# A change to a kernel

A Trainium2 kernel in raw Bass for eight cores. Each change is traced through the code before it is run; then its result is given, and at the end why.

## The inputs

From the reference program:

~~~python
kernel_name = 'mk_seq_preln_d1_jaxref_1024_676e24'
def setup_inputs(seed: int = 0):
    np.random.seed(seed)
    _w = jnp.asarray
    def _L0_attn_setup():
        import jax, jax.numpy as jnp
        import numpy as np
        key = jax.random.key(seed)
        k1, k2, k3 = jax.random.split(key, 3)
        B, S, D, N = (2, 2048, 1024, 16)
        H = D // N
        x = jax.random.normal(k1, (B, S, D), dtype=jnp.float32)
        W_qkv = jax.random.normal(k2, (N, D, 3 * H), dtype=jnp.float32) / np.sqrt(D).astype(np.float32)
        W_out = jax.random.normal(k3, (N, H, D), dtype=jnp.float32) / np.sqrt(D).astype(np.float32)
        return {'x': x, 'W_qkv': W_qkv, 'W_out': W_out}
    _L0_attn_in = _L0_attn_setup()
    def _L0_ffn_setup():
        import jax, jax.numpy as jnp
        import numpy as np
        B, S, D = (4, 2048, 1024)
        N_EXPERTS, EXPERT_SIZE = (16, 256)
        WIDTH = N_EXPERTS * EXPERT_SIZE
        key = jax.random.key(seed)
        k_x, k_w1, k_w2, k_g = jax.random.split(key, 4)
        x = jax.random.normal(k_x, (B, S, D), dtype=jnp.float32)
        w1 = jax.random.normal(k_w1, (D, WIDTH), dtype=jnp.float32) / np.sqrt(D).astype(np.float32)
        b1 = jnp.zeros((WIDTH,), dtype=jnp.float32)
        w2 = jax.random.normal(k_w2, (WIDTH, D), dtype=jnp.float32) / np.sqrt(WIDTH).astype(np.float32)
        b2 = jnp.zeros((D,), dtype=jnp.float32)
        return {'x': x, 'w1': w1, 'b1': b1, 'w2': w2, 'b2': b2}
    _L0_ffn_in = _L0_ffn_setup()
    _d = {
        "L0_attn_x": _L0_attn_in["x"],
        "L0_attn_W_qkv": _L0_attn_in["W_qkv"],
        "L0_attn_W_out": _L0_attn_in["W_out"],
        "L0_ffn_w1": _L0_ffn_in["w1"],
        "L0_ffn_b1": _L0_ffn_in["b1"],
        "L0_ffn_w2": _L0_ffn_in["w2"],
        "L0_ffn_b2": _L0_ffn_in["b2"],
    }
    _x0 = _d["L0_attn_x"]
    _d["L0_attn_x"] = jax.random.normal(jax.random.fold_in(jax.random.key(seed), 1), (8, 2048, 1024), dtype=_x0.dtype)
    del _x0
    return _d
~~~

## The kernel

This version passes the check below.

~~~python
import numpy as np
from contextlib import ExitStack
import concourse.bass as bass
import concourse.mybir as mybir
from concourse.bass_utils import run_bass_kernel_spmd
F32 = mybir.dt.float32
BF16 = mybir.dt.bfloat16
AF = mybir.ActivationFunctionType
ALU = mybir.AluOpType
AP = bass.AP
S = 2048
D = 1024
NH = 16
HD = 64
NPAIR = NH // 2
TC = 16
DC = 8
W1N = 4096
NWW = 32
TF = 512
NG = S // TF
EPS = 1e-5
MASKBIG = 3e38
STEPS = [(qb, j) for qb in range(4) for j in range(4 * qb + 4)]
NST = len(STEPS)
NSTEP = NPAIR * NST
FILL = [8 if j == 0 else 0 if j == 4 * qb + 3 else 1 for qb, j in STEPS]
def step_cols(n):
    pair, si = divmod(n, NST)
    qb, j = STEPS[si]
    qlo = max(128 * j, 512 * qb)
    return pair, qb, j, qlo, 512 * (qb + 1) - qlo, qlo - 512 * qb
def is_last(n):
    qb, j = STEPS[n % NST]
    return j == 4 * qb + 3
def is_diag(n):
    qb, j = STEPS[n % NST]
    return j >= 4 * qb
def diags(n):
    return 16 * (n // NST) + sum(is_diag(i) for i in range(n % NST))
def build_program():
    nc = bass.Bass("TRN2", target_bir_lowering=False)
    x_d = nc.dram_tensor("x", [S, D], F32, kind="ExternalInput")
    wqk_d = nc.dram_tensor("wqk", [NPAIR, 128, DC * 256], F32, kind="ExternalInput")
    wv_d = nc.dram_tensor("wv", [128, DC * D], F32, kind="ExternalInput")
    wout_d = nc.dram_tensor("wout", [NH, HD, D], F32, kind="ExternalInput")
    w1_d = nc.dram_tensor("w1", [D, W1N], F32, kind="ExternalInput")
    b1_d = nc.dram_tensor("b1", [128, NWW], F32, kind="ExternalInput")
    w2_d = nc.dram_tensor("w2", [W1N, D], F32, kind="ExternalInput")
    b2_d = nc.dram_tensor("b2", [1, D], F32, kind="ExternalInput")
    identf_d = nc.dram_tensor("identf", [128, 128], F32, kind="ExternalInput")
    maskd_d = nc.dram_tensor("maskd", [128, 128], F32, kind="ExternalInput")
    y_d = nc.dram_tensor("y", [S, D], F32, kind="ExternalOutput")
    w1b_d = nc.dram_tensor("w1b", [8, 128, DC * 512], BF16, kind="Internal")
    w2b_d = nc.dram_tensor("w2b", [128, NWW * D], BF16, kind="Internal")
    with ExitStack() as ctx:
        def sb(name, shape, dt):
            return ctx.enter_context(nc.sbuf_tensor(name, shape, dt))
        def sem(name):
            return ctx.enter_context(nc.semaphore(name))
        x_sb = sb("x_sb", [128, TC, D], F32)
        lnf_sb = sb("lnf_sb", [128, DC, S], BF16)
        wstage = sb("wstage", [128, 8, 1024], BF16)
        identb = sb("identb_sb", [128, 128], BF16)
        maskd = sb("maskd_sb", [128, 128], BF16)
        b1c_sb = sb("b1c_sb", [128, NWW], F32)
        ones_sb = sb("ones_sb", [128, 128], BF16)
        WB_sb = sb("WB_sb", [128, D], F32)
        WBp_sb = sb("WBp_sb", [128, NPAIR, HD], F32)
        with nc.sbuf_tensor("lntm_sb", [128, 4, D], BF16) as lntm_sb:
            pass
        osc_sb = sb("osc_sb", [128, 2, 1024], F32)
        bst_sb = sb("bst_sb", [128, 2, 12], F32)
        bag_sb = sb("bag_sb", [128, 16, 2], F32)
        rsd_sb = sb("rsd_sb", [128, 16, 2], F32)
        cst_sb = sb("cst_sb", [128, 1], F32)
        actx = ExitStack()
        def asb(name, shape, dt):
            return actx.enter_context(nc.sbuf_tensor(name, shape, dt))
        v_all = asb("v_all", [128, TC, NPAIR, 192], BF16)
        qpair = asb("qpair", [128, 2, S], BF16)
        kpair = asb("kpair", [128, 2, S], BF16)
        p_sb = asb("p_sb", [128, 3, 1024], BF16)
        rec_sb = asb("rec_sb", [128, 512], F32)
        t_sb = asb("t_sb", [128, TC, 128], BF16)
        actx.close()
        w2hi_sb = sb("w2hi_sb", [128, 16, D], BF16)
        h1_sb = sb("h1_sb", [128, NWW, TF], BF16)
        lnf2_sb = sb("lnf2_sb", [128, 2, DC, TF], BF16)
        arena = ctx.enter_context(nc.psum_tensor([128, 8, 512], F32))
        AR = 8 * 512
        def bankap(b, n=512, row0=0, rows=128):
            return AP(arena, row0 * AR + b * 512, [[AR, rows], [1, n]])
        def w2ap(ww, col):
            if ww < 16:
                return AP(lnf_sb, ww * D + col, [[16 * D, 128], [1, 512]])
            return AP(w2hi_sb, (ww - 16) * D + col, [[16 * D, 128], [1, 512]])
        def slotap(s, dims):
            return AP(wstage, s * 1024, [[8 * 1024, 128]] + dims)
        x_in = [sem(f"x_in{i}") for i in range(4)]
        cst_in, mask_in, b1_in = sem("cst_in"), sem("mask_in"), sem("b1_in")
        wout_in = [sem(f"wout_in{i}") for i in range(4)]
        wv_in = [sem(f"wv_in{i}") for i in range(8)]
        wqk_in = [sem(f"wqk_in{i}") for i in range(4)]
        w1_cast, w2_cast = sem("w1_cast"), sem("w2_cast")
        w1b_in = [sem(f"w1b_in{i}") for i in range(2)]
        w2b_in = [sem(f"w2b_in{i}") for i in range(4)]
        b2_in, y_out = sem("b2_in"), sem("y_out")
        pe_wb, pe_tp, pe_v, pe_qk = sem("pe_wb"), sem("pe_tp"), sem("pe_v"), sem("pe_qk")
        pe_s, pe_pv = sem("pe_s"), sem("pe_pv")
        pe_f1, pe_f2 = sem("pe_f1"), sem("pe_f2")
        act_sd, act_lnf, act_v = sem("act_sd"), sem("act_lnf"), sem("act_v")
        act_p, act_rec = sem("act_p"), sem("act_rec")
        dve_init, dve_wb, dve_st = sem("dve_init"), sem("dve_wb"), sem("dve_st")
        dve_rstd, dve_ln, dve_qk = sem("dve_rstd"), sem("dve_ln"), sem("dve_qk")
        dve_oc, dve_t, dve_mask = sem("dve_oc"), sem("dve_t"), sem("dve_mask")
        dve_h1, dve_y = sem("dve_h1"), sem("dve_y")
        pool_b2, pool_ones = sem("pool_b2"), sem("pool_ones")
        def sync(e):
            for q in range(4):
                if q > 0:
                    e.wait_ge(x_in[q - 1], 16)
                e.dma_start(
                    AP(x_sb, q * 4 * D, [[TC * D, 128], [D, 4], [1, D]]),
                    AP(x_d, q * 4 * 128 * D, [[D, 128], [128 * D, 4], [1, D]]),
                ).then_inc(x_in[q], 16)
            e.dma_start(b1c_sb[:, :], b1_d.ap()).then_inc(b1_in, 16)
            def w1_load(n):
                e.dma_start(
                    slotap(4 * (n % 2), [[1, DC * 512]]),
                    AP(w1b_d, (n % 8) * 128 * DC * 512, [[DC * 512, 128], [1, DC * 512]]),
                ).then_inc(w1b_in[n % 2], 16)
            e.wait_ge(w1_cast, 16 * 8)
            for n in range(2):
                e.wait_ge(pe_qk, 48 + 16 * n)
                w1_load(n)
            e.wait_ge(w2_cast, 16 * 8)
            for i in range(4):
                if i == 2:
                    e.wait_ge(pe_pv, NSTEP)
                buf = lnf_sb if i < 2 else w2hi_sb
                e.dma_start(
                    AP(buf, (i % 2) * 8 * D, [[16 * D, 128], [1, 8 * D]]),
                    AP(w2b_d, i * 8 * D, [[NWW * D, 128], [1, 8 * D]]),
                ).then_inc(w2b_in[i], 16)
            for g in range(NG):
                for n in range(8 * g + 2, min(8 * g + 10, 8 * NG)):
                    e.wait_ge(pe_f1, 4 * (n - 2) + 4)
                    w1_load(n)
                for i in range(8 * g, 8 * g + 8):
                    e.wait_ge(dve_y, i + 1)
                    e.dma_start(
                        AP(y_d, (i // 2) * 128 * D + 512 * (i % 2), [[D, 128], [1, 512]]),
                        x_sb[:, i // 2, 512 * (i % 2):512 * (i % 2) + 512],
                    ).then_inc(y_out, 16)
            e.wait_ge(b1_in, 16)
            for i in range(4):
                e.wait_ge(x_in[i], 16)
                e.wait_ge(w2b_in[i], 16)
            for i in range(2):
                e.wait_ge(w1b_in[i], 16 * 16)
            e.wait_ge(y_out, 16 * 8 * NG)
        def gpsimd(e):
            e.dma_start(identb[:, :], identf_d.ap()).then_inc(cst_in, 16)
            e.dma_start(maskd[:, :], maskd_d.ap()).then_inc(mask_in, 16)
            for k in range(4):
                if k == 0:
                    e.wait_ge(x_in[0], 16)
                e.dma_start(
                    slotap(2 * k, [[1024, 2], [1, 1024]]),
                    AP(wout_d, k * 256 * D, [[D, 128], [128 * D, 2], [1, D]]),
                ).then_inc(wout_in[k], 16)
            for dc in range(DC):
                e.wait_ge(pe_wb, dc // 2 + 1)
                e.dma_start(
                    slotap(dc, [[1, D]]), AP(wv_d, dc * D, [[DC * D, 128], [1, D]])
                ).then_inc(wv_in[dc], 16)
            e.memset(
                AP(v_all, 64, [[TC * NPAIR * 192, 128], [192, TC * NPAIR], [1, 64]]), 1.0
            ).then_inc(pool_ones)
            e.wait_ge(dve_wb, 1)
            e.dma_start(WB_sb[:, :], AP(b2_d, 0, [[0, 128], [1, D]])).then_inc(b2_in, 16)
            for n in range(NPAIR):
                if n == 0:
                    e.wait_ge(pe_v, TC)
                if n >= 4:
                    e.wait_ge(pe_qk, 8 * (n - 4) + 8)
                e.dma_start(
                    slotap(2 * (n % 4), [[1, DC * 256]]),
                    AP(wqk_d, n * 128 * DC * 256, [[DC * 256, 128], [1, DC * 256]]),
                ).then_inc(wqk_in[n % 4], 16)
                if n >= 4:
                    for k in range(2 * n - 8, 2 * n - 6):
                        e.dma_start(
                            AP(w1b_d, k * 128 * DC * 512, [[DC * 512, 128], [512, DC], [1, 512]]),
                            AP(w1_d, 512 * k, [[W1N, 128], [128 * W1N, DC], [1, 512]]),
                        ).then_inc(w1_cast, 16)
                        e.dma_start(
                            AP(w2b_d, 4 * k * D, [[NWW * D, 128], [D, 4], [1, D]]),
                            AP(w2_d, 4 * k * 128 * D, [[D, 128], [128 * D, 4], [1, D]]),
                        ).then_inc(w2_cast, 16)
            e.wait_ge(b2_in, 16)
            for c in range(TC):
                e.wait_ge(dve_ln, TC + c + 1)
                e.tensor_add(x_sb[:, c, :], x_sb[:, c, :], WB_sb[:, :]).then_inc(pool_b2)
            e.wait_ge(cst_in, 16)
            e.wait_ge(mask_in, 16)
            e.wait_ge(w1_cast, 16 * 8)
            e.wait_ge(w2_cast, 16 * 8)
            for i in range(4):
                e.wait_ge(wout_in[i], 16)
            for i in range(8):
                e.wait_ge(wv_in[i], 16)
            for i in range(4):
                e.wait_ge(wqk_in[i], 32)
        def tensor(e):
            def transposes(buf, bank):
                for dc in range(DC):
                    mm = e.matmul(
                        AP(arena, bank * 512 + dc * 128, [[AR, 128], [1, 128]]),
                        lntm_sb[:, buf, dc * 128:(dc + 1) * 128], identb[:, :],
                        start=True, stop=True, skip_group_check=True)
                mm.then_inc(pe_tp)
            def v_chunk(c):
                e.wait_ge(act_lnf, c + 1)
                if c == 1:
                    e.wait_ge(dve_wb, 1)
                if c >= 2:
                    e.wait_ge(act_v, c - 1)
                for h in range(2):
                    for dc in range(DC):
                        if c == 0 and h == 0:
                            e.wait_ge(wv_in[dc], 16)
                        mm = e.matmul(
                            bankap(4 + 2 * (c % 2) + h),
                            lnf_sb[:, dc, c * 128:(c + 1) * 128],
                            wstage[:, dc, h * 512:(h + 1) * 512],
                            start=(dc == 0), stop=(dc == DC - 1),
                            skip_group_check=True)
                mm.then_inc(pe_v)
            def qk(pair, m):
                ch, dc = divmod(m, DC)
                g, isk, done = ch // 2, ch % 2, 8 * pair + ch
                if m == 0:
                    e.wait_ge(wqk_in[pair % 4], 16 * (pair // 4 + 1))
                if dc == 0 and done >= 2:
                    e.wait_ge(dve_qk, done - 1)
                mm = e.matmul(
                    bankap(6 + isk),
                    AP(wstage, (pair % 4) * 2048 + dc * 256 + isk * 128,
                       [[8 * 1024, 128], [1, 128]]),
                    lnf_sb[:, dc, g * 512:(g + 1) * 512],
                    start=(dc == 0), stop=(dc == DC - 1), skip_group_check=True)
                if dc == DC - 1:
                    mm.then_inc(pe_qk)
            def score(n):
                pair, qb, j, qlo, w, off = step_cols(n)
                pr, bank = pair % 2, 2 * (n % 2)
                if j == 0:
                    e.wait_ge(dve_qk, 8 * pair + 2 * qb + 2)
                for h in range(2):
                    mm = e.matmul(
                        AP(arena, (bank + h) * 512 + off, [[AR, 128], [1, w]]),
                        kpair[h * 64:(h + 1) * 64, pr, j * 128:(j + 1) * 128],
                        qpair[h * 64:(h + 1) * 64, pr, qlo:qlo + w],
                        start=True, stop=True, skip_group_check=True)
                mm.then_inc(pe_s)
            def pv(n):
                pair, qb, j, _, w, off = step_cols(n)
                if is_diag(n):
                    e.wait_ge(dve_mask, diags(n + 1))
                for h in range(2):
                    mm = e.matmul(
                        AP(arena, (4 + h) * 512 + off, [[AR, 128], [1, w]]),
                        v_all[:, j, pair, 64 * h:64 * h + 128],
                        AP(p_sb, (n % 3) * 1024 + h * 512, [[3 * 1024, 128], [1, w]]),
                        start=(j == 0), stop=(j == 4 * qb + 3), skip_group_check=True)
                mm.then_inc(pe_pv)
            e.wait_ge(dve_init, 1)
            for kc in range(DC):
                if kc % 2 == 0:
                    e.wait_ge(wout_in[kc // 2], 16)
                for h in range(2):
                    mm = e.matmul(
                        bankap(6 + h), ones_sb[:, 0:128],
                        wstage[:, kc, h * 512:(h + 1) * 512],
                        start=(kc == 0), stop=(kc == DC - 1), skip_group_check=True)
                if kc % 2 == 1:
                    mm.then_inc(pe_wb)
            e.wait_ge(cst_in, 16)
            for c in range(TC):
                e.wait_ge(dve_ln, c + 1)
                if c >= 2:
                    e.wait_ge(act_lnf, c - 1)
                transposes(c % 4, 2 * (c % 2))
                if c >= 2:
                    v_chunk(c - 2)
            v_chunk(TC - 2)
            v_chunk(TC - 1)
            e.wait_ge(act_lnf, TC)
            e.wait_ge(act_v, TC)
            for m in range(64):
                qk(0, m)
            score(0)
            score(1)
            e.wait_ge(pool_ones, 1)
            for n in range(NSTEP):
                pair, qb, j, _, _, _ = step_cols(n)
                m = sum(FILL[:n % NST])
                fill = range(m, m + FILL[n % NST]) if pair + 1 < NPAIR else ()
                e.wait_ge(act_p, n + 1)
                if n + 2 < NSTEP:
                    score(n + 2)
                if j == 0:
                    for m in fill:
                        qk(pair + 1, m)
                    if n > 0:
                        e.wait_ge(dve_oc, 2 * (4 * pair + qb))
                pv(n)
                if j > 0:
                    for m in fill:
                        qk(pair + 1, m)
            e.wait_ge(dve_oc, 8 * NPAIR)
            for t in range(4):
                e.wait_ge(dve_ln, TC + t + 1)
                if t >= 2:
                    e.wait_ge(act_lnf, TC + t - 1)
                transposes(t, 4 + 2 * (t % 2))
            for g in range(NG):
                e.wait_ge(act_lnf, TC + 4 * g + 4)
                for ww in range(NWW):
                    n = NWW * g + ww
                    if ww % 4 == 0:
                        e.wait_ge(w1b_in[(n // 4) % 2], 16 * (n // 8 + 1))
                    if n >= 4:
                        e.wait_ge(dve_h1, n - 3)
                    for dc in range(DC):
                        mm = e.matmul(
                            bankap(ww % 4, TF),
                            AP(wstage, 4 * ((n // 4) % 2) * 1024 + dc * 512 + (ww % 4) * 128,
                               [[8 * 1024, 128], [1, 128]]),
                            lnf2_sb[:, g % 2, dc, :],
                            start=(dc == 0), stop=(dc == DC - 1), skip_group_check=True)
                    mm.then_inc(pe_f1)
                    if g + 1 < NG and ww in (16, 18, 20, 22):
                        t = (ww - 16) // 2
                        e.wait_ge(dve_ln, TC + 4 * (g + 1) + t + 1)
                        if t > 0:
                            e.wait_ge(act_lnf, TC + 4 * (g + 1) + t)
                        transposes(t, 4)
                for i in range(8 * g, 8 * g + 8):
                    c2, dh = (i // 2) % 4, i % 2
                    if i >= 2:
                        e.wait_ge(dve_y, i - 1)
                    for ww in range(NWW):
                        if i == 0 and ww % 8 == 0:
                            e.wait_ge(w2b_in[ww // 8], 16)
                        if i == 8 * g and ww >= 28:
                            e.wait_ge(dve_h1, NWW * g + ww + 1)
                        mm = e.matmul(
                            bankap(6 + dh), h1_sb[:, ww, 128 * c2:128 * c2 + 128],
                            w2ap(ww, 512 * dh),
                            start=(ww == 0), stop=(ww == NWW - 1), skip_group_check=True)
                    mm.then_inc(pe_f2)
        def scalar(e):
            def std(k, i0):
                e.wait_ge(dve_st, 4 * k + 4)
                e.activation(
                    AP(rsd_sb, i0 * 2, [[32, 128], [2, 4]]),
                    AP(bag_sb, i0 * 2 + 1, [[32, 128], [2, 4]]),
                    AF.Sqrt, bias=cst_sb[:, 0:1]).then_inc(act_sd)
            def lnf_evict(idx, dst, bank):
                e.wait_ge(pe_tp, idx + 1)
                e.activation(
                    dst, AP(arena, bank * 512, [[AR, 128], [128, 8], [1, 128]]),
                    AF.Identity).then_inc(act_lnf)
            def v_evict(c):
                e.wait_ge(pe_v, c + 1)
                e.activation(
                    AP(v_all, c * NPAIR * 192,
                       [[TC * NPAIR * 192, 128], [192, NPAIR], [128, 2], [1, HD]]),
                    AP(arena, (4 + 2 * (c % 2)) * 512,
                       [[AR, 128], [128, NPAIR], [64, 2], [1, HD]]),
                    AF.Identity).then_inc(act_v)
            e.wait_ge(dve_init, 2)
            std(0, 0)
            for c in range(TC):
                if c % 4 == 0 and c < 12:
                    std(c // 4 + 1, c + 4)
                lnf_evict(c, lnf_sb[:, :, c * 128:c * 128 + 128], 2 * (c % 2))
                if c >= 2:
                    v_evict(c - 2)
            v_evict(TC - 2)
            v_evict(TC - 1)
            def reciprocal(ep):
                e.wait_ge(dve_oc, 2 * ep + 2)
                if ep >= 1:
                    e.wait_ge(dve_t, ep)
                e.activation(rec_sb[0:64, :], osc_sb[64:128, ep % 2, 0:512], AF.Ln)
                e.activation(rec_sb[64:128, :], osc_sb[0:64, ep % 2, 512:1024], AF.Ln)
                e.drain()
                e.activation(rec_sb[:, :], rec_sb[:, :], AF.Exp, scale=-1.0).then_inc(act_rec)
            ep = 0
            for n in range(NSTEP):
                _, _, _, _, w, off = step_cols(n)
                e.wait_ge(pe_s, n + 1)
                if n >= 3:
                    e.wait_ge(pe_pv, n - 2)
                e.activation(
                    AP(p_sb, (n % 3) * 1024, [[3 * 1024, 128], [512, 2], [1, w]]),
                    AP(arena, 2 * (n % 2) * 512 + off, [[AR, 128], [512, 2], [1, w]]),
                    AF.Exp, scale=0.125).then_inc(act_p)
                if n >= 3 and is_last(n - 3):
                    reciprocal(ep)
                    ep += 1
            reciprocal(ep)
            for g in range(NG):
                std(4 + g, 4 * (g % 2))
                for t in range(4):
                    lnf_evict(
                        TC + 4 * g + t, lnf2_sb[:, g % 2, :, t * 128:t * 128 + 128],
                        4 + 2 * (t % 2) if g == 0 else 4)
        def vector(e):
            def stats(src, idx):
                pb = idx % 2
                e.drain()
                e.bn_stats(bst_sb[:, pb, 0:6], x_sb[:, src, 0:512])
                e.bn_stats(bst_sb[:, pb, 6:12], x_sb[:, src, 512:1024])
                e.drain()
                e.bn_aggr(bag_sb[:, idx, :], bst_sb[:, pb, :]).then_inc(dve_st)
            def rstd(k, i0):
                e.drain()
                e.wait_ge(act_sd, k + 1)
                e.reciprocal(
                    AP(rsd_sb, i0 * 2 + 1, [[32, 128], [2, 4]]),
                    AP(rsd_sb, i0 * 2, [[32, 128], [2, 4]])).then_inc(dve_rstd)
            def normalize(k, src, idx, buf, used):
                if used > 0:
                    e.wait_ge(pe_tp, used)
                e.drain()
                e.wait_ge(dve_rstd, k + 1)
                e.tensor_scalar(
                    lntm_sb[:, buf, :], x_sb[:, src, :],
                    bag_sb[:, idx, 0:1], rsd_sb[:, idx, 1:2],
                    op0=ALU.subtract, op1=ALU.mult).then_inc(dve_ln)
            def qk_evict(pair, ch):
                dst = kpair if ch % 2 else qpair
                g = ch // 2
                e.wait_ge(pe_qk, 8 * pair + ch + 1)
                e.tensor_copy(
                    dst[:, pair % 2, g * 512:(g + 1) * 512], bankap(6 + ch % 2)
                ).then_inc(dve_qk)
            def mask(n):
                e.wait_ge(act_p, n + 1)
                p = AP(p_sb, (n % 3) * 1024, [[3 * 1024, 128], [512, 2], [1, 128]])
                e.tensor_tensor(
                    p, p, AP(maskd, 0, [[128, 128], [0, 2], [1, 128]]), op=ALU.min
                ).then_inc(dve_mask)
            def o_copy(n):
                pair, qb, _, _, _, _ = step_cols(n)
                ep = 4 * pair + qb
                e.wait_ge(pe_pv, n + 1)
                for h in range(2):
                    e.tensor_copy(
                        osc_sb[:, ep % 2, h * 512:(h + 1) * 512], bankap(4 + h)
                    ).then_inc(dve_oc)
            def o_finish(ep):
                pair, qb = divmod(ep, 4)
                e.wait_ge(act_rec, ep + 1)
                e.tensor_mul(
                    AP(rec_sb, 0, [[512, 128], [32, 16], [1, 32]]),
                    AP(rec_sb, 0, [[512, 128], [32, 16], [1, 32]]),
                    AP(WBp_sb, pair * HD + 16 * qb, [[NPAIR * HD, 128], [1, 16], [0, 32]]))
                e.drain()
                for h in range(2):
                    for par in range(2):
                        e.tensor_mul(
                            AP(t_sb, par * 64 * TC * 128 + h * 64 + 16 * qb,
                               [[TC * 128, 64], [128, TC], [1, 16]]),
                            AP(osc_sb, h * 64 * 2048 + (ep % 2) * 1024 + h * 512 + par,
                               [[2048, 64], [2, TC], [32, 16]]),
                            AP(rec_sb, h * 64 * 512 + par, [[512, 64], [2, TC], [32, 16]]))
                e.drain()
                xs = AP(x_sb, 128 * pair + 16 * qb, [[TC * D, 128], [D, TC], [64, 2], [1, 16]])
                e.tensor_add(
                    xs, xs,
                    AP(t_sb, 16 * qb, [[TC * 128, 128], [128, TC], [64, 2], [1, 16]]),
                ).then_inc(dve_t)
            e.memset(ones_sb[:, :], 1.0).then_inc(dve_init)
            e.memset(cst_sb[:, 0:1], EPS).then_inc(dve_init)
            e.wait_ge(pe_wb, 4)
            e.tensor_copy(
                WBp_sb[0:64, :, :], AP(arena, 6 * 512, [[AR, 64], [128, NPAIR], [1, HD]]))
            e.tensor_copy(
                WBp_sb[64:128, :, :],
                AP(arena, 64 * AR + 6 * 512 + 64, [[AR, 64], [128, NPAIR], [1, HD]])
            ).then_inc(dve_wb)
            for q in range(5):
                if q < 4:
                    e.wait_ge(x_in[q], 16)
                    for c in range(4 * q, 4 * q + 4):
                        stats(c, c)
                    rstd(q, 4 * q)
                if q > 0:
                    for c in range(4 * q - 4, 4 * q):
                        normalize(q - 1, c, c, c % 4, c - 3)
            for ch in range(8):
                qk_evict(0, ch)
            ep = 0
            e.wait_ge(mask_in, 16)
            for n in range(NSTEP):
                pair, si = divmod(n, NST)
                if is_diag(n):
                    mask(n)
                if n >= 4 and is_last(n - 4):
                    o_finish(ep)
                    ep += 1
                if pair + 1 < NPAIR:
                    for ch in range(sum(FILL[:si]) // DC, sum(FILL[:si + 1]) // DC):
                        qk_evict(pair + 1, ch)
                if is_last(n):
                    o_copy(n)
            e.drain()
            o_finish(ep)
            for t in range(4):
                stats(t, t)
            rstd(4, 0)
            for t in range(4):
                normalize(4, t, t, t, TC)
            e.wait_ge(b1_in, 16)
            for g in range(NG):
                i0 = 4 * ((g + 1) % 2)
                for ww in range(NWW):
                    e.wait_ge(pe_f1, NWW * g + ww + 1)
                    e.tensor_scalar(
                        h1_sb[:, ww, :], bankap(ww % 4, TF), b1c_sb[:, ww:ww + 1], 0.0,
                        op0=ALU.add, op1=ALU.max).then_inc(dve_h1)
                    if g + 1 < NG:
                        if ww in (1, 3, 5, 7):
                            t = ww // 2
                            stats(4 * (g + 1) + t, i0 + t)
                        if ww == 9:
                            rstd(5 + g, i0)
                        if ww in (11, 12, 13, 14):
                            t = ww - 11
                            normalize(5 + g, 4 * (g + 1) + t, i0 + t, t, TC + 4 * g + 4)
                for i in range(8 * g, 8 * g + 8):
                    c, dh = i // 2, i % 2
                    e.wait_ge(pe_f2, i + 1)
                    if dh == 0:
                        e.wait_ge(pool_b2, c + 1)
                    e.tensor_add(
                        x_sb[:, c, 512 * dh:512 * dh + 512], bankap(6 + dh),
                        x_sb[:, c, 512 * dh:512 * dh + 512]).then_inc(dve_y)
        with nc.Block() as block:
            block.sync(sync)
            block.gpsimd(gpsimd)
            block.tensor(tensor)
            block.vector(vector)
            block.scalar(scalar)
    return nc
def kernel(L0_attn_x, L0_attn_W_qkv, L0_attn_W_out, L0_ffn_w1, L0_ffn_b1,
           L0_ffn_w2, L0_ffn_b2):
    x = np.ascontiguousarray(np.asarray(L0_attn_x, dtype=np.float32))
    wqkv = np.ascontiguousarray(np.asarray(L0_attn_W_qkv, dtype=np.float32))
    wqk = np.ascontiguousarray(
        wqkv[:, :, :128].reshape(NPAIR, 2, DC, 128, 2, HD).transpose(0, 3, 2, 4, 1, 5)
    ).reshape(NPAIR, 128, DC * 256)
    wv = np.ascontiguousarray(
        wqkv[:, :, 128:].reshape(NH, DC, 128, HD).transpose(2, 1, 0, 3)
    ).reshape(128, DC * D)
    wout = np.ascontiguousarray(np.asarray(L0_attn_W_out, dtype=np.float32))
    w1 = np.ascontiguousarray(np.asarray(L0_ffn_w1, dtype=np.float32))
    b1 = np.ascontiguousarray(np.asarray(L0_ffn_b1, dtype=np.float32).reshape(NWW, 128).T)
    w2 = np.ascontiguousarray(np.asarray(L0_ffn_w2, dtype=np.float32))
    b2 = np.ascontiguousarray(np.asarray(L0_ffn_b2, dtype=np.float32)).reshape(1, -1)
    identf = np.eye(128, dtype=np.float32)
    maskd = np.triu(np.full((128, 128), MASKBIG, dtype=np.float32))
    nc = build_program()
    in_maps = []
    for b in range(8):
        in_maps.append({
            "x": np.ascontiguousarray(x[b]),
            "wqk": wqk, "wv": wv, "wout": wout, "w1": w1, "b1": b1,
            "w2": w2, "b2": b2, "identf": identf, "maskd": maskd,
        })
    res = run_bass_kernel_spmd(nc, in_maps, core_ids=list(range(8)))
    out = np.stack([np.asarray(r["y"]) for r in res.results], axis=0)
    return out
~~~

## The check

Each version is built for the chip and then run in the instruction-level simulator with its race detector on. The run must end, and the outputs must be finite and agree with the reference within bounds. A version can fail by a data race, a semaphore race, a deadlock, NaN or inf, wrong values, a read of memory that it has not written, or a refusal by the build. The simulator fills memory that was never written with NaN and refuses most reads of bytes that still belong to an earlier tile. The race detector takes semaphore waits and drains, with what follows from them, as order. Queue order serves between TensorE's matmuls and transposes, except in the row-tile case below; on another engine it does not order a compute instruction's write after an earlier compute instruction's read, whatever the distance. It also counts as data races, when nothing orders them, two engines on one PSUM bank and 32-partition quadrant, reads included; two matmuls from different row tiles of one tiling mode into one bank and quadrant; and two Pool instructions in which different Q7 cores both read or both write the same 16 partitions, the cores being counted from each operand's start partition. A wait on an engine's compute instruction covers its earlier compute instructions. Most reads of SBUF or PSUM bytes last written under another tensor's name are refused, padding included.

## Change 1, to the kernel above

~~~diff
--- before.py
+++ after.py
@@ -24,7 +24,13 @@
 STEPS = [(qb, j) for qb in range(4) for j in range(4 * qb + 4)]
 NST = len(STEPS)
 NSTEP = NPAIR * NST
-FILL = [8 if j == 0 else 0 if j == 4 * qb + 3 else 1 for qb, j in STEPS]
+FILL = (
+    [8, 0, 0, 0]
+    + [6, 1, 1, 0, 0, 1, 1, 1]
+    + [5, 1, 1, 1, 1, 1, 1, 1, 1, 0, 0, 1]
+    + [7, 2, 2, 2, 2, 0, 0, 2, 2, 2, 2, 2, 2, 2, 2, 0]
+)
+NP = 4
 def step_cols(n):
     pair, si = divmod(n, NST)
     qb, j = STEPS[si]
@@ -80,7 +86,7 @@
         v_all = asb("v_all", [128, TC, NPAIR, 192], BF16)
         qpair = asb("qpair", [128, 2, S], BF16)
         kpair = asb("kpair", [128, 2, S], BF16)
-        p_sb = asb("p_sb", [128, 3, 1024], BF16)
+        p_sb = asb("p_sb", [128, NP, 1024], BF16)
         rec_sb = asb("rec_sb", [128, 512], F32)
         t_sb = asb("t_sb", [128, TC, 128], BF16)
         actx.close()
@@ -108,6 +114,7 @@
         b2_in, y_out = sem("b2_in"), sem("y_out")
         pe_wb, pe_tp, pe_v, pe_qk = sem("pe_wb"), sem("pe_tp"), sem("pe_v"), sem("pe_qk")
         pe_s, pe_pv = sem("pe_s"), sem("pe_pv")
+        pe_qkh, pe_pvh = sem("pe_qkh"), sem("pe_pvh")
         pe_f1, pe_f2 = sem("pe_f1"), sem("pe_f2")
         act_sd, act_lnf, act_v = sem("act_sd"), sem("act_lnf"), sem("act_v")
         act_p, act_rec = sem("act_p"), sem("act_rec")
@@ -132,7 +139,7 @@
                 ).then_inc(w1b_in[n % 2], 16)
             e.wait_ge(w1_cast, 16 * 8)
             for n in range(2):
-                e.wait_ge(pe_qk, 48 + 16 * n)
+                e.wait_ge(pe_qk, 24 + 8 * n)
                 w1_load(n)
             e.wait_ge(w2_cast, 16 * 8)
             for i in range(4):
@@ -184,7 +191,7 @@
                 if n == 0:
                     e.wait_ge(pe_v, TC)
                 if n >= 4:
-                    e.wait_ge(pe_qk, 8 * (n - 4) + 8)
+                    e.wait_ge(pe_qk, 4 * (n - 4) + 4)
                 e.dma_start(
                     slotap(2 * (n % 4), [[1, DC * 256]]),
                     AP(wqk_d, n * 128 * DC * 256, [[DC * 256, 128], [1, DC * 256]]),
@@ -239,20 +246,24 @@
                             skip_group_check=True)
                 mm.then_inc(pe_v)
             def qk(pair, m):
-                ch, dc = divmod(m, DC)
-                g, isk, done = ch // 2, ch % 2, 8 * pair + ch
+                g, turn, dc = m // 16, m // 8 % 2, m % 8
                 if m == 0:
                     e.wait_ge(wqk_in[pair % 4], 16 * (pair // 4 + 1))
-                if dc == 0 and done >= 2:
-                    e.wait_ge(dve_qk, done - 1)
-                mm = e.matmul(
-                    bankap(6 + isk),
-                    AP(wstage, (pair % 4) * 2048 + dc * 256 + isk * 128,
-                       [[8 * 1024, 128], [1, 128]]),
-                    lnf_sb[:, dc, g * 512:(g + 1) * 512],
-                    start=(dc == 0), stop=(dc == DC - 1), skip_group_check=True)
+                if dc == 0 and turn == 0 and pair + g > 0:
+                    e.wait_ge(dve_qk, 8 * pair + 2 * g)
+                if dc == 0 and turn == 1:
+                    e.wait_ge(pe_qkh, 4 * pair + g + 1)
+                for isk in range(2):
+                    r = 64 * (isk ^ turn)
+                    mm = e.matmul(
+                        bankap(6 + isk),
+                        AP(wstage, r * 8192 + (pair % 4) * 2048 + dc * 256 + isk * 128,
+                           [[8 * 1024, 64], [1, 128]]),
+                        lnf_sb[r:r + 64, dc, g * 512:(g + 1) * 512],
+                        start=(dc == 0 and turn == 0), stop=(dc == DC - 1 and turn == 1),
+                        skip_group_check=True)
                 if dc == DC - 1:
-                    mm.then_inc(pe_qk)
+                    mm.then_inc(pe_qk if turn else pe_qkh)
             def score(n):
                 pair, qb, j, qlo, w, off = step_cols(n)
                 pr, bank = pair % 2, 2 * (n % 2)
@@ -265,17 +276,25 @@
                         qpair[h * 64:(h + 1) * 64, pr, qlo:qlo + w],
                         start=True, stop=True, skip_group_check=True)
                 mm.then_inc(pe_s)
-            def pv(n):
+            def pv(n, k):
                 pair, qb, j, _, w, off = step_cols(n)
-                if is_diag(n):
-                    e.wait_ge(dve_mask, diags(n + 1))
+                turn = k ^ (n & 1)
+                if k == 0:
+                    e.wait_ge(act_p, n + 1)
+                    if is_diag(n):
+                        e.wait_ge(dve_mask, diags(n + 1))
+                else:
+                    e.wait_ge(pe_pvh, n + 1)
                 for h in range(2):
+                    r = 64 * (h ^ turn)
                     mm = e.matmul(
                         AP(arena, (4 + h) * 512 + off, [[AR, 128], [1, w]]),
-                        v_all[:, j, pair, 64 * h:64 * h + 128],
-                        AP(p_sb, (n % 3) * 1024 + h * 512, [[3 * 1024, 128], [1, w]]),
-                        start=(j == 0), stop=(j == 4 * qb + 3), skip_group_check=True)
-                mm.then_inc(pe_pv)
+                        v_all[r:r + 64, j, pair, 64 * h:64 * h + 128],
+                        AP(p_sb, r * NP * 1024 + (n % NP) * 1024 + h * 512,
+                           [[NP * 1024, 64], [1, w]]),
+                        start=(j == 0 and k == 0), stop=(j == 4 * qb + 3 and k == 1),
+                        skip_group_check=True)
+                mm.then_inc(pe_pv if k else pe_pvh)
             e.wait_ge(dve_init, 1)
             for kc in range(DC):
                 if kc % 2 == 0:
@@ -303,23 +322,28 @@
                 qk(0, m)
             score(0)
             score(1)
+            e.wait_ge(act_p, 1)
+            score(2)
             e.wait_ge(pool_ones, 1)
             for n in range(NSTEP):
                 pair, qb, j, _, _, _ = step_cols(n)
                 m = sum(FILL[:n % NST])
-                fill = range(m, m + FILL[n % NST]) if pair + 1 < NPAIR else ()
-                e.wait_ge(act_p, n + 1)
-                if n + 2 < NSTEP:
-                    score(n + 2)
+                fill = list(range(m, m + FILL[n % NST])) if pair + 1 < NPAIR else []
+                if j > 0:
+                    pv(n, 0)
+                if n + 3 < NSTEP:
+                    e.wait_ge(act_p, n + 2)
+                    score(n + 3)
                 if j == 0:
-                    for m in fill:
+                    for m in fill[:-1]:
                         qk(pair + 1, m)
+                    fill = fill[-1:]
                     if n > 0:
                         e.wait_ge(dve_oc, 2 * (4 * pair + qb))
-                pv(n)
-                if j > 0:
-                    for m in fill:
-                        qk(pair + 1, m)
+                    pv(n, 0)
+                for m in fill:
+                    qk(pair + 1, m)
+                pv(n, 1)
             e.wait_ge(dve_oc, 8 * NPAIR)
             for t in range(4):
                 e.wait_ge(dve_ln, TC + t + 1)
@@ -404,13 +428,13 @@
             for n in range(NSTEP):
                 _, _, _, _, w, off = step_cols(n)
                 e.wait_ge(pe_s, n + 1)
-                if n >= 3:
-                    e.wait_ge(pe_pv, n - 2)
+                if n >= NP:
+                    e.wait_ge(pe_pv, n - NP + 1)
                 e.activation(
-                    AP(p_sb, (n % 3) * 1024, [[3 * 1024, 128], [512, 2], [1, w]]),
+                    AP(p_sb, (n % NP) * 1024, [[NP * 1024, 128], [512, 2], [1, w]]),
                     AP(arena, 2 * (n % 2) * 512 + off, [[AR, 128], [512, 2], [1, w]]),
                     AF.Exp, scale=0.125).then_inc(act_p)
-                if n >= 3 and is_last(n - 3):
+                if n >= 4 and is_last(n - 4):
                     reciprocal(ep)
                     ep += 1
             reciprocal(ep)
@@ -443,16 +467,15 @@
                     lntm_sb[:, buf, :], x_sb[:, src, :],
                     bag_sb[:, idx, 0:1], rsd_sb[:, idx, 1:2],
                     op0=ALU.subtract, op1=ALU.mult).then_inc(dve_ln)
-            def qk_evict(pair, ch):
-                dst = kpair if ch % 2 else qpair
-                g = ch // 2
-                e.wait_ge(pe_qk, 8 * pair + ch + 1)
-                e.tensor_copy(
-                    dst[:, pair % 2, g * 512:(g + 1) * 512], bankap(6 + ch % 2)
-                ).then_inc(dve_qk)
+            def qk_evict(pair, g):
+                e.wait_ge(pe_qk, 4 * pair + g + 1)
+                for isk, dst in enumerate((qpair, kpair)):
+                    e.tensor_copy(
+                        dst[:, pair % 2, g * 512:(g + 1) * 512], bankap(6 + isk)
+                    ).then_inc(dve_qk)
             def mask(n):
                 e.wait_ge(act_p, n + 1)
-                p = AP(p_sb, (n % 3) * 1024, [[3 * 1024, 128], [512, 2], [1, 128]])
+                p = AP(p_sb, (n % NP) * 1024, [[NP * 1024, 128], [512, 2], [1, 128]])
                 e.tensor_tensor(
                     p, p, AP(maskd, 0, [[128, 128], [0, 2], [1, 128]]), op=ALU.min
                 ).then_inc(dve_mask)
@@ -464,28 +487,32 @@
                     e.tensor_copy(
                         osc_sb[:, ep % 2, h * 512:(h + 1) * 512], bankap(4 + h)
                     ).then_inc(dve_oc)
-            def o_finish(ep):
+            def o_finish(ep, part):
                 pair, qb = divmod(ep, 4)
-                e.wait_ge(act_rec, ep + 1)
-                e.tensor_mul(
-                    AP(rec_sb, 0, [[512, 128], [32, 16], [1, 32]]),
-                    AP(rec_sb, 0, [[512, 128], [32, 16], [1, 32]]),
-                    AP(WBp_sb, pair * HD + 16 * qb, [[NPAIR * HD, 128], [1, 16], [0, 32]]))
-                e.drain()
-                for h in range(2):
-                    for par in range(2):
-                        e.tensor_mul(
-                            AP(t_sb, par * 64 * TC * 128 + h * 64 + 16 * qb,
-                               [[TC * 128, 64], [128, TC], [1, 16]]),
-                            AP(osc_sb, h * 64 * 2048 + (ep % 2) * 1024 + h * 512 + par,
-                               [[2048, 64], [2, TC], [32, 16]]),
-                            AP(rec_sb, h * 64 * 512 + par, [[512, 64], [2, TC], [32, 16]]))
-                e.drain()
-                xs = AP(x_sb, 128 * pair + 16 * qb, [[TC * D, 128], [D, TC], [64, 2], [1, 16]])
-                e.tensor_add(
-                    xs, xs,
-                    AP(t_sb, 16 * qb, [[TC * 128, 128], [128, TC], [64, 2], [1, 16]]),
-                ).then_inc(dve_t)
+                if part == 0:
+                    e.wait_ge(act_rec, ep + 1)
+                    e.tensor_mul(
+                        AP(rec_sb, 0, [[512, 128], [32, 16], [1, 32]]),
+                        AP(rec_sb, 0, [[512, 128], [32, 16], [1, 32]]),
+                        AP(WBp_sb, pair * HD + 16 * qb, [[NPAIR * HD, 128], [1, 16], [0, 32]]))
+                elif part < 5:
+                    h, par = divmod(part - 1, 2)
+                    if part == 1:
+                        e.drain()
+                    e.tensor_mul(
+                        AP(t_sb, par * 64 * TC * 128 + h * 64 + 16 * qb,
+                           [[TC * 128, 64], [128, TC], [1, 16]]),
+                        AP(osc_sb, h * 64 * 2048 + (ep % 2) * 1024 + h * 512 + par,
+                           [[2048, 64], [2, TC], [32, 16]]),
+                        AP(rec_sb, h * 64 * 512 + par, [[512, 64], [2, TC], [32, 16]]))
+                else:
+                    e.drain()
+                    xs = AP(x_sb, 128 * pair + 16 * qb,
+                            [[TC * D, 128], [D, TC], [64, 2], [1, 16]])
+                    e.tensor_add(
+                        xs, xs,
+                        AP(t_sb, 16 * qb, [[TC * 128, 128], [128, TC], [64, 2], [1, 16]]),
+                    ).then_inc(dve_t)
             e.memset(ones_sb[:, :], 1.0).then_inc(dve_init)
             e.memset(cst_sb[:, 0:1], EPS).then_inc(dve_init)
             e.wait_ge(pe_wb, 4)
@@ -504,24 +531,23 @@
                 if q > 0:
                     for c in range(4 * q - 4, 4 * q):
                         normalize(q - 1, c, c, c % 4, c - 3)
-            for ch in range(8):
-                qk_evict(0, ch)
-            ep = 0
+            for g in range(4):
+                qk_evict(0, g)
             e.wait_ge(mask_in, 16)
-            for n in range(NSTEP):
-                pair, si = divmod(n, NST)
-                if is_diag(n):
-                    mask(n)
-                if n >= 4 and is_last(n - 4):
-                    o_finish(ep)
-                    ep += 1
-                if pair + 1 < NPAIR:
-                    for ch in range(sum(FILL[:si]) // DC, sum(FILL[:si + 1]) // DC):
-                        qk_evict(pair + 1, ch)
-                if is_last(n):
+            for n in range(NSTEP + 10):
+                if n < NSTEP:
+                    pair, si = divmod(n, NST)
+                    if is_diag(n):
+                        mask(n)
+                    if pair + 1 < NPAIR:
+                        for g in range(sum(FILL[:si]) // 16, sum(FILL[:si + 1]) // 16):
+                            qk_evict(pair + 1, g)
+                for part in range(5, -1, -1):
+                    last = n - 5 - part
+                    if 0 <= last < NSTEP and is_last(last):
+                        o_finish(4 * (last // NST) + STEPS[last % NST][0], part)
+                if n < NSTEP and is_last(n):
                     o_copy(n)
-            e.drain()
-            o_finish(ep)
             for t in range(4):
                 stats(t, t)
             rstd(4, 0)
~~~

### Trace

1. The diff, hunk by hunk.
 - `FILL` becomes a 40-entry table and `NP = 4` is new.
 - `p_sb` grows from 3 to 4 slots (2 KiB more per partition).
 - Semaphores `pe_qkh` and `pe_pvh` are added.
 - The `sync` and `gpsimd` waits on `pe_qk` are halved.
 - `qk` is split into 64-row halves (`turn`) on banks 6 and 7.
 - `pv(n, k)` is split the same way on banks 4 and 5.
 - The PE main loop runs three scores ahead and places fills between `pv(n, 0)` and `pv(n, 1)`.
 - ACT gates p slots on `pe_pv >= n - NP + 1` and calls `reciprocal` after exp(last + 4) instead of exp(last + 3).
 - DVE `qk_evict(pair, g)` evicts two banks.
 - `o_finish` becomes six parts spread over DVE trips last + 5 to last + 10, and the loop runs `NSTEP + 10` trips.

2. Fill totals: 8 + 11 + 14 + 31 = 64. `m` 0..63 gives `g = m // 16`, `turn`, `dc = m % 8`, so each pair does 4 groups × 2 turns × 8 dc. `pe_qk` counts 4 per pair. The `gpsimd` wait `4 * (n - 4) + 4` means that all of pair n-4 is done, and `24 + 8 * n` means pair 5, then pair 7. These match the old 48 and 64 at 8 per pair.

3. Do two row tiles meet in one bank in `qk`? On turn 0 bank 6 takes rows 0-63 and bank 7 rows 64-127; turn 1 swaps them. Between the turns stands `e.wait_ge(pe_qkh, 4 * pair + g + 1)`, whose increment rides the last turn-0 matmul and covers the earlier ones. The next group's turn 0 waits for `dve_qk >= 8 * pair + 2 * g`, and those evictions follow `pe_qk`. The Trainium skill's PSUM page says that different row tiles writing one bank need software ordering, and these waits supply it. `start` appears once per bank and group, so the second half accumulates.

4. The same question for `pv`: bank 4+h takes row tile `h ^ turn` with `turn = k ^ (n & 1)`. For n=4: k=0 gives turn 0, k=1 gives turn 1. For n=5: k=0 gives turn 1, the same tile as just before, so queue order is enough. Within one n, `e.wait_ge(pe_pvh, n + 1)` separates the tiles. `start` is only at j=0, k=0. The operand offset `r * NP * 1024` with row pitch `NP * 1024` selects partition r correctly.

5. Scores: score(n+3) writes the bank pair of n+1, after `e.wait_ge(act_p, n + 2)`, hence after exp(n+1) has read it. score(2) waits for `act_p >= 1`. exp(n) rewrites slot n%4 only after `pe_pv >= n - 3`, so pv(n-4) is complete, and its mask came before it through `dve_mask`. All closed.

6. Evictions: DVE evicts group 0 of the next pair at trip 6 (sum 16 after index 6), and PE needs it at index 9, where m=16 is issued. score(40), issued at n=37, needs `dve_qk >= 10`, which that eviction supplies. No cycle there.

7. Epilogue timing is the larger move. `last = n - 5 - part` puts part 0 at trip last+5 and part 5, which carries `.then_inc(dve_t)`, at trip last+10. The unchanged `reciprocal(ep)` still holds `if ep >= 1: e.wait_ge(dve_t, ep)`. ACT calls it between exp(last + 4) and exp(last + 5). Can DVE always reach the previous epilogue's trip last+10 without an exp that lies beyond that call?

8. First trips. The last steps are 3, 11, 23, 39, then 43, 51 and so on.
 - reciprocal(0) follows exp(7) and waits only for `dve_oc >= 2`, given by `o_copy(3)`.
 - reciprocal(1) follows exp(15) and needs `dve_t >= 1`, set at DVE trip 13. Trips up to 13 mask steps up to 11 only, so it passes.
 - reciprocal(2) follows exp(27) and needs `dve_t >= 2`, set at trip 21. Masks by then reach step 21, so it passes.
 - reciprocal(3) follows exp(43) and needs `dve_t >= 3`, set at trip 33. It passes.

9. Pair boundary: qb=0 of pair 1 has four steps, 40..43. reciprocal(4) follows exp(47), since `is_last(43)` is true (43 % 40 = 3, j = 3, qb = 0). It needs `dve_t >= 4`. The fourth increment belongs to ep 3, last = 39, so part 5 is at DVE trip 49.

10. DVE on the way to 49: at trip 48, index 8 of `STEPS` is qb=1, j=4, so `is_diag(48)` holds and `mask(48)` comes first in the trip with `e.wait_ge(act_p, n + 1)`, that is `act_p >= 49`. That is exp(48). On ACT, exp(48) comes after reciprocal(4) in program order. At that moment `act_p` is 48 and `dve_t` is 3. ACT waits for DVE trip 49; DVE waits at trip 48 for exp(48).

11. Could another path supply either count? `dve_t` is incremented only by part 5, and `act_p` only by the exp activations, both in order on their own engines. The older kernel did the whole `o_finish(3)` at trip 43, before the masks of 48, so the extra six trips create the cycle. PE cannot break it; it too stops, in `pv(48, 0)` waiting for `act_p >= 49`.

12. Remaining parts of `o_finish`: part 1 drains after part 0's multiply of `rec_sb`, and part 5 drains after the four `t_sb` writes. `o_copy` of ep reuses an `osc_sb` half whose reads in ep-2 precede a part-5 drain, up to the stop. No earlier fault was found.

13. Weighing: the cycle between ACT and DVE at step 48 depends on no timing and is met on every schedule. The row-tile and slot changes hold up to there. The forecast is a deadlock.

Verdict before the run: it deadlocks (chance of passing: 3 in 100).

### Result

The version deadlocked.

~~~text
DeadlockException: Deadlock detected!
simulate(): machine quiescent with 5 timeline(s) still parked — deadlock:
  Core 0: ACT waits for DVE, DVE waits for ACT.
  Core 0: ACT is stuck at I-9002 (EventSemaphore, just before kernel.py:423): dve_t (Sem155) is 3 and must be >= 4. DVE I-7657 (TensorTensor, kernel.py:512) would add 1, but comes 8 instructions after I-7649, where DVE is stuck; 28 more instructions would add to it.
  Core 0: DVE is stuck at I-7649 (EventSemaphore, just before kernel.py:479): act_p (Sem146) is 48 and must be >= 49. ACT I-9009 (Activation, kernel.py:433) would add 1, but comes 7 instructions after I-9002, where ACT is stuck; 271 more instructions would add to it.
  Core 0: SP is stuck at I-55 (EventSemaphore, just before kernel.py:136): w1_cast (Sem123) is 64 and must be >= 128. PL I-249 (DMACopy, kernel.py:201) would add 16, but comes 2 instructions after I-247, where PL is stuck; 3 more instructions would add to it.
  Core 0: PL is stuck at I-247 (EventSemaphore, just before kernel.py:195): pe_qk (Sem136) is 9 and must be >= 12. PE I-1724 (Matmult, kernel.py:258) would add 1, but comes 160 instructions after I-1564, where PE is stuck; 22 more instructions would add to it.
  Core 0: PE is stuck at I-1564 (EventSemaphore, just before kernel.py:273): act_p (Sem146) is 48 and must be >= 49. ACT I-9009 (Activation, kernel.py:433) would add 1, but comes 7 instructions after I-9002, where ACT is stuck; 271 more instructions would add to it.
~~~

## Trying a fix

Steps 9 to 11 found this fault: ACT parked at dve_t 3 of 4 is reciprocal(4), DVE parked at act_p 48 of 49 is mask(48). SP, PL and PE wait downstream. A repair that moves the parts on DVE must put part 5 of epilogue 3 at trip 47 or earlier; this one keeps each epilogue's parts in ascending order.

~~~diff
--- before.py
+++ after.py
@@ -543,6 +543,6 @@
                         for g in range(sum(FILL[:si]) // 16, sum(FILL[:si + 1]) // 16):
                             qk_evict(pair + 1, g)
-                for part in range(5, -1, -1):
-                    last = n - 5 - part
+                for part in range(6):
+                    last = n - 5 - (part + 1) // 2
                     if 0 <= last < NSTEP and is_last(last):
                         o_finish(4 * (last // NST) + STEPS[last % NST][0], part)
~~~

The six parts now fill trips last+5 to last+8, so for last = 39 the `dve_t` increment falls at trip 47, where no mask waits for exp(48). Two epilogues are at least four steps apart and never share a trip, so ascending order keeps the part 1 drain before part 2. No space is added. The new risk is a race or wait cycle in the split matmuls that the deadlock hid; none is visible in the recount, so passing is likely. Chance of passing: 89 in 100.

The patched version passed the check.

The pass confirms that the deadlock is gone and shows no second fault; the patched version was not run on a chip. It cures the fault and adds no wait, but gives up part of the spread: parts 1 and 2, and 3 and 4, share a trip. "must put part 5 of epilogue 3 at trip 47 or earlier" is too strict: trip 48 would serve if part 5 stood ahead of `mask(n)` there.

## Why change 1 failed

A semaphore increment may not stand, on its engine, behind a wait for work that, directly or through other engines, comes only after the wait which needs that increment. That rule follows from the program order of ACT and DVE in the code. Before the change, DVE ran the whole of an epilogue in one trip, ahead of the next epilogue's `reciprocal`. A chip would hang too: the Trainium skill's page on debugging hangs lists unsatisfiable semaphore waits as a cause.

The trace in hindsight. The forecast was right, by the real cause. Steps 9 and 10 decided it.

Step 11 is false in "it too stops, in `pv(48, 0)`": at n=47 the main loop already runs `e.wait_ge(act_p, n + 2)`, that is 49, before `score(50)`. PE therefore stops in trip 47: the message puts it just before kernel.py:273, which is the matmul of `score`. The threshold is the same, so the finding stands. The trace also missed a second cycle over the same `dve_t` count: even without `mask(48)`, DVE would have stopped at trip 48 in `o_finish(4, 0)`, which waits for `act_rec >= 5` from reciprocal(4), while part 5 of epilogue 3 came only at trip 49. The patch removes this one too, since part 5 now comes at trip 47. Step 1 is inexact on the fills: at j = 0 all but the last of them come before `pv(n, 0)`, which does not touch the cycle.

The other counts hold on recount: fills 64, increments at trips 13, 21, 33 and 49, `score(40)` needing 10. The patched version keeps the row-tile waits of steps 3 and 4, and its run raised no objection to them.

To carry over. When an epilogue on one engine is spread over later trips, recompute at which trip its semaphore increment now falls, and check at the shortest distance between epilogues (here across a pair boundary) that nothing ahead of it on its engine, in an earlier trip or earlier in the same one, waits on work queued behind the consumer's wait.
